# A change to a kernel

A Trainium2 kernel in raw Bass. Each change is traced through the code before it is run; then its result is given, and at the end why.

## The inputs

From the reference program:

~~~python
kernel_name = 'mk_gnn_preln_d4_gnn_r16_098c9e'
~~~

The reference program's inputs, by name, type and shape:

~~~text
x: float32 [3125, 256]
src: int32 [103125]
dst: int32 [103125]
edge_weight: float32 [103125]
L0_gnn_W1: float32 [256, 256]
L0_gnn_W2: float32 [256, 256]
L0_gnn_b: float32 [256]
L1_gnn_W: float32 [256, 256]
L1_gnn_b: float32 [256]
L1_gnn_W1: float32 [256, 256]
L1_gnn_b1: float32 [256]
L1_gnn_W2: float32 [256, 256]
L1_gnn_b2: float32 [256]
L2_gnn_W0: float32 [256, 256]
L2_gnn_b0: float32 [256]
L2_gnn_W1: float32 [256, 256]
L2_gnn_b1: float32 [256]
L2_gnn_gamma: float32 [256]
L2_gnn_beta: float32 [256]
L3_gnn_W: float32 [256, 256]
L3_gnn_attn_l: float32 [4, 64]
L3_gnn_attn_r: float32 [4, 64]
~~~

## The kernel

This version passes the check below. Parts that the changes do not touch are left out, as marked.

~~~python
import concourse.bass as bass
from concourse import mybir
import math
from contextlib import ExitStack
F32 = mybir.dt.float32
I32 = mybir.dt.int32
BF16 = mybir.dt.bfloat16
F32R = mybir.dt.float32r
ALU = mybir.AluOpType
ACT = mybir.ActivationFunctionType
AX = mybir.AxisListType
P = 128
N = 3125
D = 256
NT = -(-N // P)
NP = NT * P
E = 103125
EC = -(-E // P)
EP = EC * P
SH = 64
WS = 3 * SH
SB = 8
G = 26
NG = EC // G
GS = 8
GR = 1
NGS = -(-EC // GS)
# ... lines 28 to 33 stand in the diff
TAIL = 24
KF = EP + EC
MANY = 256
LN_EPS = 1e-5
H = 4
HD = D // H
FW = HD + 1
def skewed(eng, n, main, late=None, begun=False):
    late = late or (lambda k, s, r: None)
    if not begun:
        main(0, 0, 0)
    with eng.Fori(0, (n - 1) // 2) as i:
        main(2 * i + 1, 1, i)
        late(2 * i, 0, i)
        main(2 * i + 2, 0, i + 1)
        late(2 * i + 1, 1, i)
    if n % 2 == 0:
        main(n - 1, 1, n // 2 - 1)
        late(n - 2, 0, n // 2 - 1)
        late(n - 1, 1, n // 2 - 1)
    else:
        late(n - 1, 0, n // 2)
def overlapped(eng, step):
    assert NT % 2
    m = NT // 2
    step((0, 0, 0), None)
    with eng.Fori(0, m - 1) as i:
        step((2 * i + 1, 1, i), (2 * i, 0))
        step((2 * i + 2, 0, i + 1), (2 * i + 1, 1))
    step((NT - 2, 1, m - 1), (NT - 3, 0))
    step((NT - 1, 0, m), (NT - 2, 1), last=True)
    step(None, (NT - 1, 0))
class Chain:
    def __init__(self, eng, sem):
        self.eng, self.sem, self.n, self.rounds = eng, sem, 0, 0
    def do(self, ins):
        self.n += 1
        ins.then_inc(self.sem, 1)
    def after(self):
        self.eng.wait_ge(self.sem, self.rounds + self.n)
    def run(self, n, per, tile):
        start = self.n
        def counted(k, s, r):
            self.n, self.rounds = start, k * per
            tile(k, s, r)
            assert self.n - start == per, self.n - start
        skewed(self.eng, n, counted)
        self.n, self.rounds = start + n * per, 0
class Shared:
    pass
def build(nc, x_in, src, dst, ew, iota, spot, dstg, vecs, cols, w0, w1, w2, w3, out):
    ctx = ExitStack()
    sems = {}
    def sem(name):
        if name not in sems:
            sems[name] = ctx.enter_context(nc.semaphore(name))
        return sems[name]
    with ctx:
        def sb(name, shape, dt=F32, c=ctx):
            return c.enter_context(nc.sbuf_tensor(name, shape, dt))
        table = nc.dram_tensor("table", [CELLS + EP, 2], F32)
        keyflat = nc.dram_tensor("keyflat", [KF + 2 * EP + TAIL * EC], F32)
        counts = nc.dram_tensor("counts", [NT, P, NT, P], F32)
        counts_b = nc.dram_tensor("counts_b", [NT, P, NT, P], BF16)
        counts_t = nc.dram_tensor("counts_t", [NT, P, NT, P], BF16)
        x1 = nc.dram_tensor("x_kept", [P, NT, D], F32)
        psum = ctx.enter_context(nc.psum_tensor("psum", [P, 8, 512], F32))
        xs = sb("xs", [P, NT, D])
        hx = sb("hx", [P, NT, D + 1])
        ident = sb("ident", [P, P])
        rso = sb("rso", [P, NT])
        dinv = sb("dinv", [P, NT])
        stats = sb("stats", [P, NT, 6])
        mv = sb("mv", [P, NT, 2])
        rstd = sb("rstd", [P, NT])
        shift = sb("shift", [P, NT])
        eps = sb("eps", [P, 1])
        shared = Shared()
        shared.most = sb("most", [P, 1])
        def layernorm_stats(ch):
# ... lines 114 to 127 left out
        shared.psum, shared.xs = psum, xs
# ... lines 129 to 142 left out
def phase_edges_and_l0(nc, sem, sb, a):
    psum, xs, hx, ident, rso, dinv = a.psum, a.xs, a.hx, a.ident, a.rso, a.dinv
# ... lines 145 to 149 left out
    with ctx:
# ... lines 151 to 163 left out
        tk = buf("tk", [P, 2, NT, P, 2])
        zero = tk[:, 1, :, :, :].rearrange("p j d c -> p (j d c)")
# ... lines 166 to 169 left out
        wt = region[:, 2, :].rearrange("p (j s) -> p j s", j=NT)
# ... lines 171 to 180 left out
        wl1, hhi, wsp, dstg = pieces(tk[:, 0, :, :, :].rearrange("p j d c -> p (j d c)"), (F32, 4, D),
# ... lines 182 to 201 left out
        hk = buf("hk", [P, D])
# ... lines 203 to 213 left out
        g1 = buf("g1", [P, D])
# ... lines 215 to 225 left out
        pL = psum[:, 5:8, :]
# ... lines 227 to 233 left out
        def _(eng):
# ... lines 235 to 262 left out
            def load(k, s, r):
# ... lines 264 to 267 left out
                eng.wait_ge(sem("wt"), k + 1)
# ... lines 269 to 275 left out
                for n, (lo, hi) in enumerate(((0, 12), (12, NT))):
                    eng.dma_start(tk[:, s, lo:hi, :, :].rearrange("p j d c -> p (j d c)"),
                                  tz[bass.ds(k, 1), :, 2 * P * lo:2 * P * hi].rearrange("a p c -> (a p) c"))\
                       .then_inc(sem(f"tk{s}{n}"), 16)
# ... lines 280 to 283 left out
        def _(eng):
# ... lines 285 to 295 left out
            do(eng.affine_select(out=ident[:, :], in_=ident[:, :], compare_op=ALU.not_equal, fill=1.0,
# ... lines 297 to 303 left out
            for g in range(NGS):
# ... lines 305 to 310 left out
                elif g == late:
# ... lines 312 to 324 left out
        def _(eng):
# ... lines 326 to 450 left out
            do(eng.tensor_copy(wsp[:, 1, :], ewt[:, :]))
            after()
            do(eng.tensor_tensor(wsp[:, 2, :], ewt[:, :], wsp[:, 1, :], ALU.subtract))
            after()
            eng.wait_ge(sem("io2"), 1)
            def onehot(g, s, r):
                cols = lambda t: t[:, bass.ds(G * g, G)].unsqueeze(1)
                if not (isinstance(g, int) and g == 0):
                    eng.wait_ge(sem("hfree"), g)
                eng.tensor_tensor(hlo[:, s, :, :], cols(lob).to_broadcast([P, P, G]), io2, ALU.is_equal).then_inc(sem("hot"), 1)
                do(eng.tensor_tensor(hhi[:, s, 0, :, :], cols(hib).to_broadcast([P, NT, G]), io2[:, 0:NT, :], ALU.is_equal))
                after()
                for n in range(3):
                    eng.tensor_tensor(hhi[:, s, 1 + n, :, :], hhi[:, s, 0, :, :], cols(wsp[:, n, :]).to_broadcast([P, NT, G]),
                                      ALU.mult).then_inc(sem("hot"), 1)
            ch.run(NG, 1, onehot)
            eng.wait_ge(sem("ldx"), 32)
            a.layernorm_stats(ch)
            a.aggregate_stats(ch)
            eng.wait_ge(sem("deg"), 1)
            php = ph.rearrange("p (a n) -> p a n", a=4)
            do(eng.tensor_scalar(od2[:, 0, :], php[:, 0, :], 1.0, None, ALU.max))
            do(eng.tensor_scalar(od3[:, 1, :], php[:, 1, :], 1.0, None, ALU.add))
            after()
            for n in range(2, 4):
                do(eng.tensor_tensor(od3[:, 1, :], od3[:, 1, :], php[:, n, :], ALU.add))
                after()
            do(eng.tensor_scalar(od2[:, 1, :], od3[:, 1, :], 1e-30, None, ALU.max))
            after()
            eng.sem_inc(sem("stat"), 1)
            eng.wait_ge(sem("stat_r"), 3)
            do(eng.reciprocal(rso[:, :], od3[:, 0, :]))
            do(eng.tensor_scalar(gm[:, :], od2[:, 1, :], 1e-30, None, ALU.is_gt))
            do(eng.reciprocal(dinv[:, :], od2[:, 0, :]))
            do(eng.reciprocal(rstd[:, :], shift[:, :]))
            after()
            do(eng.tensor_tensor(dinv[:, :], dinv[:, :], gm[:, :], ALU.mult))
            do(eng.scalar_tensor_tensor(out=shift[:, :], in0=mv[:, :, 0], scalar=-1.0, in1=rstd[:, :], op0=ALU.mult, op1=ALU.mult))
            after()
            do(eng.tensor_tensor(od3[:, 0, :], rstd[:, :], rso[:, :], ALU.mult))
            do(eng.tensor_tensor(od3[:, 1, :], shift[:, :], rso[:, :], ALU.mult))
            do(eng.memset(hx[:, :, D:D + 1], 1.0))
            after()
            eng.sem_inc(sem("scaled"), 1)
            eng.wait_ge(sem("fold"), 1)
            do(eng.tensor_copy(wz[:, :, :].rearrange("p c o -> p (c o)"), pwz))
            do(eng.tensor_tensor(bz[:, :], pbz, col[:, 2:4], ALU.add))
            after()
            eng.sem_inc(sem("tv"), 14)
            for c in range(2, QB):
                dedupe(c)
            do(eng.tensor_reduce(a.most[:, :], valT[:, :, 0], AX.X, ALU.max))
            do(eng.memset(acc[:, :, :], 0.0))
            after()
            eng.sem_inc(sem("ab"), 2)
            eng.sem_inc(sem("af"), 3)
            ch2 = Chain(eng, sem("dve2"))
            begun = ch.n
            def step(cur, prev, last=False):
                row = lambda t, k: t[:, bass.ds(k, 1), :].rearrange("p a d -> p (a d)")
                def lift(n):
                    j, z = prev
                    if n < 12:
                        part, more = acc[:, n % 2, 512 * (n // 2):512 * (n // 2) + 512], pL[:, n % 3, :]
                    else:
                        part, more = acc[:, :, 3072:NP], pL[:, 0, 0:2 * P].rearrange("p (o s) -> p o s", o=2)
                    eng.wait_ge(sem("ag"), 13 * j + n + 2)
                    eng.tensor_tensor(part, part, more, ALU.add).then_inc(sem("af"), 1)
                def itself(w):
                    eng.tensor_tensor(w, w, ident[:, :], ALU.add).then_inc(sem("diag"), 1)
                def own():
                    j, z = prev
                    ch2.n, ch2.rounds = 0, j
                    eng.wait_ge(sem("g1"), j + 1)
                    ch2.do(eng.tensor_tensor(row(xs, j), row(xs, j), bc[:, 1, :], ALU.add))
                    ch2.after()
                def fill(*chunks):
                    if last:
                        for n in chunks:
                            lift(n)
# ... lines 531 to 536 stand in the diff
                    one = lambda t: t[:, bass.ds(k, 1)]
                    eng.wait_ge(sem("q"), k + 1)
                    eng.wait_ge(sem("abfree"), k + 1)
                    do(eng.tensor_scalar(q[:, :], pq[:, 0:D], one(rso), None, ALU.mult))
                    do(eng.tensor_scalar(msk[:, :], pq[:, D:D + 1], 0.0, None, ALU.is_gt))
                    after()
                    eng.wait_ge(sem("hk"), k + 1)
                    do(eng.tensor_tensor(ab[:, 0, :], q[:, :], hk[:, :], ALU.add))
                    after()
                    eng.tensor_tensor(ab[:, 1, :], q[:, :], hk[:, :], ALU.mult).then_inc(sem("ab"), 1)
# ... lines 547 to 553 stand in the diff
                if cur:
                    eng.wait_ge(sem("e"), k + 1)
                    do(eng.scalar_tensor_tensor(out=e1[:, :], in0=pe, scalar=msk[:, :], in1=bc[:, 0, :], op0=ALU.mult, op1=ALU.add))
                    after()
                    do(eng.scalar_tensor_tensor(out=e2[:, :], in0=e1[:, :], scalar=0.01, in1=e1[:, :], op0=ALU.mult, op1=ALU.max))
# ... lines 559 to 565 stand in the diff
                    do(eng.reciprocal(nrm[:, 3:4], nrm[:, 2:3]))
                    after()
                    do(eng.scalar_tensor_tensor(out=row(xs, k), in0=e2[:, :], scalar=nrm[:, 3:4], in1=row(xs, k),
                                                op0=ALU.mult, op1=ALU.add))
                    after()
                    eng.sem_inc(sem("pass"), 1)
                    do(eng.bn_stats(st1[:, :], row(xs, k)))
                    after()
                    eng.sem_inc(sem("pass"), 1)
# ... lines 575 to 581 stand in the diff
                    do(eng.tensor_tensor(ln1[:, 2:3], ln1[:, 1:2], one(dinv), ALU.mult))
                    after()
                    do(eng.scalar_tensor_tensor(out=ln1[:, 3:4], in0=mv1[:, 0:1], scalar=-1.0, in1=ln1[:, 2:3],
# ... lines 585 to 591 stand in the diff
            overlapped(eng, step)
        @block.scalar
        def _(eng):
            kf = lambda t: t.rearrange("(p c) -> p c", p=P)
            eng.wait_ge(sem("pool"), 4)
            for d in (keyflat[0:EP], keyflat[KF + EP:KF + 2 * EP]):
                eng.dma_start(kf(d), sent).then_inc(sem("flat"), 16)
            for d, w in ((keyflat[EP:KF], 1), (keyflat[KF + 2 * EP:KF + 2 * EP + TAIL * EC], TAIL)):
                eng.dma_start(d.rearrange("(p c) -> p c", p=w), sent[0:w, :]).then_inc(sem("flat"), 16)
            eng.wait_ge(sem("key"), 1)
            eng.dma_start(kf(keyflat[KF:KF + EP]), key).then_inc(sem("flat"), 16)
            eng.wait_ge(sem("flat"), 80)
            blocks = blocks_of(eng)
            def windows(c):
                s, e = c % 2, c * P * P
                cut = lambda t, off: t[off:off + P * P].rearrange("(p e) -> p e", e=P)
                def window(t, off):
                    base = t[bass.ds(off, P)]
                    return bass.AP(tensor=base.tensor, offset=base.offset, ap=[[P, P], [1, P + SH - 1]])
                if c > 1:
                    eng.wait_ge(sem("cols"), c - 1)
                eng.dma_start(kb[:, s, :], cut(keyflat, KF + e)).then_inc(sem(f"base{s}"), 16)
                eng.dma_start(ewb[:, s, :], cut(a.ew, e)).then_inc(sem(f"base{s}"), 16)
                with eng.Fori(0, blocks) as b:
                    eng.wait_ge(sem(f"free{s}"), (c // 2) * blocks + b + 1)
                    for to, t, off in ((win[:, s, 0, :], keyflat, SH * b + (KF + e + 1)),
                                       (win[:, s, 1, :], keyflat, (KF + e - SH) - SH * b),
                                       (ewin[:, s, :], a.ew, SH * b + (e + 1))):
                        eng.dma_start(to[:, 0:P + SH - 1], window(t, off)).then_inc(sem(f"win{s}"), 16)
                    eng.wait_ge(sem(f"base{s}"), 32 * (c // 2) + 32)
                    eng.activation(kbp[:, s, :], kb[:, s, :], ACT.Copy)
                    eng.wait_ge(sem(f"win{s}"), 48 * ((c // 2) * blocks + b) + 48)
                    eng.activation(ewp[:, s, 0:P + SH - 1], ewin[:, s, 0:P + SH - 1], ACT.Copy).then_inc(sem(f"inp{s}"), 1)
            windows(0)
            windows(1)
            eng.wait_ge(sem("ldm"), 64)
            eng.activation(io2, io[:, :].unsqueeze(2).to_broadcast([P, P, G]), ACT.Copy).then_inc(sem("io2"), 1)
            eng.wait_ge(sem("stat"), 1)
            eng.activation(od3[:, 0, :], od2[:, 0, :], ACT.Sqrt).then_inc(sem("stat_r"), 1)
            eng.activation(shift[:, :], mv[:, :, 1], ACT.Sqrt, bias=eps[:, :]).then_inc(sem("stat_r"), 1)
            eng.wait_ge(sem("stat_r"), 2)
            eng.activation(od2[:, 0, :], od2[:, 1, :], ACT.Sqrt).then_inc(sem("stat_r"), 1)
            eng.sem_inc(sem("ct"), 2)
            eng.sem_inc(sem("wt"), 2)
            eng.wait_ge(sem("scaled"), 1)
            for t in range(NT):
                eng.activation(hx[:, t, 0:D], xs[:, t, :], ACT.Relu, bias=od3[:, 1, t:t + 1], scale=od3[:, 0, t:t + 1])\
                   .then_inc(sem("u"), 1)
            eng.wait_ge(sem("tv"), 14)
            for c in range(2, QB):
                windows(c)
            eng.sem_inc(sem("abfree"), 1)
            def take(k, g):
                w = min(4, NT - 4 * g)
                eng.wait_ge(sem("tc"), 7 * k + g + 1)
                if g == 0 and not (isinstance(k, int) and k == 0):
                    eng.wait_ge(sem("cs_out"), 16 * k)
                eng.activation(cs[:, 4 * g:4 * g + w, :].rearrange("p j d -> p (j d)"), pC[:, g % 3, 0:w * P], ACT.Copy)\
                   .then_inc(sem("tv"), 1)
            def normal(k, to):
                eng.wait_ge(sem("ss"), k + 1)
                eng.activation(nrm[:, 1:2], nrm[:, 0:1], ACT.Sqrt).then_inc(sem("root"), 1)
                eng.wait_ge(sem("var1"), k + 1)
                eng.activation(ln1[:, 0:1], mv1[:, 1:2], ACT.Sqrt, bias=eps[:, :]).then_inc(sem("sd1"), 1)
                eng.wait_ge(sem("ln1"), k + 1)
                eng.sem_inc(sem("pass"), 1)
                eng.activation(to[:, :], xs[:, bass.ds(k, 1), :].rearrange("p a d -> p (a d)"), ACT.Relu,
                               bias=ln1[:, 3:4], scale=ln1[:, 2:3]).then_inc(sem("g1"), 1)
            def step(cur, prev, last=False):
                if not cur:
                    return
                k, s, r = cur
# ... lines 664 to 676 stand in the diff
                eng.wait_ge(sem("ab"), k + 2)
                eng.activation(hk[:, :], xs[:, bass.ds(k, 1), :].rearrange("p a d -> p (a d)"), ACT.Relu,
                               bias=one(shift), scale=one(rstd)).then_inc(sem("hk"), 1)
                if prev:
                    eng.wait_ge(sem("ct_out"), 16 * k)
                eng.activation(ct, tk[:, s, :, :, 0], ACT.Copy).then_inc(sem("ct"), 1)
                eng.wait_ge(sem("ct"), k + 3)
                eng.sem_inc(sem("pass"), 1)
                eng.dma_start(counts_t[:, :, bass.ds(k, 1), :].rearrange("j p k s -> p (j k) s"), ct).then_inc(sem("ct_out"), 16)
                eng.wait_ge(sem("abt"), k + 1)
                eng.activation(abT[:, :, :].rearrange("p c n -> p (c n)"), pab, ACT.Copy).then_inc(sem("abfree"), 1)
                if prev:
                    eng.wait_ge(sem("cb_out"), 16 * k)
                eng.activation(cb, cs, ACT.Copy).then_inc(sem("cb"), 1)
                eng.wait_ge(sem("cb"), k + 1)
                eng.sem_inc(sem("pass"), 1)
                eng.dma_start(counts_b[bass.ds(k, 1), :, :, :].rearrange("a p j d -> (a p) j d"), cb).then_inc(sem("cb_out"), 16)
                if last:
                    normal(k, hk)
                else:
                    for g in range(3):
                        take(k + 1, g)
            for g in range(3):
                take(0, g)
            overlapped(eng, step)
        @block.tensor
        def _(eng):
            mm = lambda o, l, r_, st, sp: eng.matmul(o, l, r_, start=st, stop=sp, skip_group_check=True)
            eng.wait_ge(sem("const"), 1)
            eng.wait_ge(sem("run"), 1)
            eng.transpose(pg[0:1, 0:P], st[:, 5:6], ident[:, :]).then_inc(sem("run_t"), 1)
            blocks = blocks_of(eng)
            def dedupe(c):
                def zeros(st, sp):
                    return [mm(t, identb[:, :], zbb[:, :], st, sp) for t in (pF, pB, pW)]
                def same(m, b):
                    eng.wait_ge(sem("eq"), 8 * (c * blocks + b) + m + 1)
                    for f, p in ((0, pF), (1, pB)):
                        for h in range(SB * P // 512):
                            last = mm(p, identb[:, :], eq[:, m % 2, f, 512 * h:512 * h + 512], False, False)
                    last.then_inc(sem("ef"), 1)
                def weights(m, b):
                    eng.wait_ge(sem("we"), 8 * (c * blocks + b) + m + 3)
                    for h in range(SB * P // 512):
                        last = mm(pW, ident[:, :], wF[:, m % 2, 512 * h:512 * h + 512], False, False)
                    last.then_inc(sem("wf"), 1)
                first = zeros(True, False)
                if c == 0:
                    first[1].then_inc(sem("ef"), 2)
                    first[2].then_inc(sem("wf"), 2)
                with eng.Fori(0, blocks) as b:
                    same(0, b)
                    for m in range(1, SH // SB):
                        same(m, b)
                        weights(m - 1, b)
                    weights(SH // SB - 1, b)
                zeros(False, True)[2].then_inc(sem("sums"), 1)
                if c == 0:
                    eng.wait_ge(sem("run"), 2)
                    for i in range(2):
                        last = eng.transpose(pg[0:1, GR * NGS * i:GR * NGS * (i + 1)], gmm[:, i:i + 1], ident[0:GR * NGS, 0:GR * NGS])
                    last.then_inc(sem("run_t"), 1)
                eng.wait_ge(sem("red"), c + 1)
                for i in range(3):
                    last = eng.transpose(pt[:, i, :], red[:, i, :], ident[:, :])
                last.then_inc(sem("turned"), 1)
            dedupe(0)
            dedupe(1)
            mm(ph, identb[:, :], zbb[:, 0:4 * NT], True, False).then_inc(sem("hfree"), 1)
            def degrees(g, s, r):
                eng.wait_ge(sem("hot"), 4 * g + 4)
                for c in range(G):
                    last = mm(ph, hlo[:, s, :, c], hhi[:, s, :, :, c].rearrange("p a n -> p (a n)"), False, False)
                last.then_inc(sem("hfree"), 1)
            skewed(eng, NG, degrees)
            mm(ph, identb[:, :], zbb[:, 0:4 * NT], False, True).then_inc(sem("deg"), 1)
            eng.wait_ge(sem("ld3"), 96)
            for m in range(2):
                for c in range(2):
                    mm(pwz[:, m * D:(m + 1) * D], wl1[:, c, m * P:(m + 1) * P], wl1[:, 2 + c, :], c == 0, c == 1)
            for m in range(2):
                for c in range(2):
                    last = mm(pbz[:, m:m + 1], wl1[:, 2 + c, m * P:(m + 1) * P], col[:, c:c + 1], c == 0, c == 1)
            last.then_inc(sem("fold"), 1)
            for c in range(2, QB):
                dedupe(c)
            def turn(k, s, g):
                for j in range(4 * g, min(NT, 4 * g + 4)):
                    o = (j - 4 * g) * P
# ... lines 766 to 771 stand in the diff
                    for g in range(7):
                        eng.wait_ge(sem("tv"), 14 + 7 * k + g + 1)
                        for j in range(4 * g, min(NT, 4 * g + 4)):
                            if not prev:
                                eng.wait_ge(sem("u"), j + 1)
                            mul = mm(pq, cs[:, j, :], hx[:, j, :], j == 0, j == NT - 1)
                        if g == 0:
# ... lines 779 to 796 stand in the diff
                        mul = eng.transpose(pab[:, c * P:(c + 1) * P], ab[:, c // 2, (c % 2) * P:(c % 2 + 1) * P], ident[:, :])
                    mul.then_inc(sem("abt"), 1)
                def dense():
                    eng.wait_ge(sem("abfree"), k + 2)
# ... lines 801 to 820 stand in the diff
                        turn(k + 1, 1 - s, g)
            eng.sem_inc(sem("ag"), 1)
            eng.wait_ge(sem("cols"), QB)
            eng.wait_ge(sem("tk00"), 16)
            for g in range(3):
                turn(0, 0, g)
            overlapped(eng, step)
def phase_l12(nc, sem, sb, a, f):
    psum, xs, hx, ident = a.psum, a.xs, a.hx, a.ident
    flat2 = lambda t: t.rearrange("p a d -> p (a d)")
    with ExitStack() as ctx:
        def buf(name, shape, dt=F32):
            return sb(name, shape, dt, ctx)
        s_ = lambda n: sem("l2_" + n)
        JC, NB, LAG = 5, 3, 3
        NQ = -(-NT // 4)
        tiles = lambda g: range(4 * g, min(NT, 4 * g + 4))
        real = lambda g: min(N, (4 * g + 4) * P) - 4 * g * P
        first = lambda g: min(4 * g, 3 * g + 4)
        batch = lambda g: range(first(g), first(g + 1))
        filled = lambda g: slice(first(g) * P, min(N, first(g + 1) * P))
        assert first(NQ) == NT
        rows = lambda t: min(P, N - t * P)
        m_ = lambda n: sem("m_" + n)
        acc, wz, wo, bz, dinv = a.acc, a.wz, a.wo, a.bz, a.dinv
        NM = -(-NT // 4)
        pairs_of = lambda n: [(i, range(4 * n + 2 * i, min(NT, 4 * n + 2 * i + 2))) for i in range((len(tiles(n)) + 1) // 2)]
        wide = lambda n: len(tiles(n)) * P
        part = lambda n: slice(4 * n * P, 4 * n * P + wide(n))
        over = lambda two: slice(two.start * P, two.stop * P)
        done2 = lambda n: min((NT + 1) // 2, 2 * n + 2)
        zT = buf("l1zT", [P, 2, 2, 4 * P])
        pS, pZ, pD, pA, pz = psum[:, 0, :], psum[:, 1:3, :], psum[:, 3:5, :], psum[:, 5, :], psum[:, 6:8, :]
        more = buf("l2m", [P, NB, 2, 4, JC, P], BF16)
        ca = [more[:, n, 0, :, :, :] for n in range(NB)]
        cb = [more[:, n, 1, :, :, :] for n in range(NB)]
        both = buf("l2both", [P, 2, 4, JC, P], F32R)
        zr = buf("l2z", [P, 2, NT, D], F32R)
        zz = buf("l2zz", [P, 2, 2 * D])
        hT = acc
        yT = hx[:, :, :].rearrange("p t d -> p (t d)")[:, 0:2 * NP].rearrange("p (o s) -> p o s", o=2)
        h3 = zT[:, :, :, :].rearrange("p a b n -> p (a b n)").rearrange("p (r d) -> p r d", d=D)
        NH = h3.shape[1]
        w = buf("l2w", [P, 4, D])
        col = buf("l2col", [P, 10])
        b1 = buf("l2b1", [P, D])
        sd, rs, sh = (buf("l2" + n, [P, NT]) for n in ("sd", "rs", "sh"))
        st2, mv2, sd2, A, B = buf("l2st", [P, 2, NQ, 6]), buf("l2mv", [P, 2, 2]), buf("l2sd2", [P, 2]), buf("l2A", [P, 2]), buf("l2B", [P, 2])
        w3, at, prod = buf("l3w", [P, 2, D + 2 * H]), buf("l3at", [P, 2, D]), buf("l3prod", [P, 2, D])
        h3T = buf("l3hT", [P, 2, 2, P])
        b0c, gamma, beta = col[:, 4:6], col[:, 6:8], col[:, 8:10]
        pY = [psum[:, 4 + 2 * u:6 + 2 * u, :] for u in range(2)]
        pX = [psum[:, 2 * u:2 * u + 2, :] for u in range(2)]
        pT3, pF = psum[:, 4:6, 0:D], psum[:, 6:8, 0:D + 2 * H]
        block = ctx.enter_context(nc.Block())
        @block.sync
        def _(eng):
            eng.dma_start(w[:, :, :], a.w2.rearrange("(c p) o -> p c o", p=P)).then_inc(s_("par"), 16)
            eng.dma_start(b1[:, :], a.vecs[3:4, :].to_broadcast([P, D])).then_inc(s_("par"), 16)
            eng.dma_start(col[:, :], a.cols).then_inc(s_("par"), 16)
            for n in range(NQ * JC):
                g, j0 = n // JC, JC * (n % JC)
                nt = len(batch(g))
                if n >= NB:
                    eng.wait_ge(s_("sum"), n - NB + 1)
                for t, d in ((ca, a.counts_b), (cb, a.counts_t)):
                    eng.dma_start(t[n % NB][:, 0:nt, :, :].rearrange("p k j d -> p k (j d)"),
                                  d.ap()[first(g):first(g) + nt, :, j0:j0 + JC, :].rearrange("k p j d -> p k (j d)"))\
                       .then_inc(s_(f"c{n % NB}"), 16)
                if n == 2 * NB:
                    eng.wait_ge(m_("x"), (NT + 1) // 2)
                    eng.dma_start(a.x1.ap(), xs[:, :, :]).then_inc(s_("kept"), 16)
                if n == NB:
                    eng.dma_start(w3[:, :, 0:D], a.w3.rearrange("(c p) o -> p c o", p=P)).then_inc(s_("par3"), 16)
                    for i in range(2):
                        eng.dma_start(at[:, i, :], a.vecs[6 + i:7 + i, :].to_broadcast([P, D])).then_inc(s_("par3"), 16)
        @block.gpsimd
        def _(eng):
            eng.wait_ge(s_("edge"), 1)
            eng.partition_all_reduce(f.edges[:, :], f.edge[:, :], P, bass.bass_isa.ReduceOp.max).then_inc(s_("edges"), 1)
# ... lines 901 to 974 left out
        def _(eng):
            mm = lambda o, l, r_, st, sp: eng.matmul(o, l, r_, start=st, stop=sp, skip_group_check=True)
# ... lines 977 to 982 left out
            def hidden(n):
                for m in range(2):
                    if n:
                        eng.wait_ge(m_("h"), 2 * (n - 1) + m + 1)
                    for c in range(2):
                        if m == 0:
                            eng.wait_ge(m_("y"), 2 * n + c + 1)
                        last = mm(pZ[:, m, 0:wide(n)], wz[:, c, m * P:(m + 1) * P], acc[:, c, part(n)], c == 0, c == 1)
                    last.then_inc(m_("Z"), 1)
            def final(n):
                eng.wait_ge(m_("h"), 2 * n + 2)
                for i, two in pairs_of(n):
                    if n:
                        eng.wait_ge(m_("x"), 2 * (n - 1) + i + 1)
                    for q, t in enumerate(two):
                        for c in range(2):
                            last = mm(pD[:, i, q * D:(q + 1) * D], zT[:, n % 2, c, (2 * i + q) * P:(2 * i + q + 1) * P], wo[:, c, :], c == 0, c == 1)
# ... lines 1000 to 1008 left out
            def neighbour(n, i, two):
# ... lines 1010 to 1012 left out
                for q, t in enumerate(two):
                    for c in range(2):
                        last = mm(pz[:, i, q * D:(q + 1) * D], hT[:, c, t * P:(t + 1) * P], w[:, 2 + c, :], c == 0, c == 1)
# ... lines 1016 to 1033 left out
            for n in range(NQ * JC):
# ... lines 1035 to 1037 left out
                if n % JC == 0:
                    if g > 1:
                        eng.wait_ge(s_("y"), 2 * (g - 1))
                    for o in range(2):
                        for c in range(2):
                            mm(out[:, o, 0:cols], w[:, c, o * P:(o + 1) * P], hT[:, c, first(g) * P:first(g) * P + cols], c == 0, False)
# ... lines 1044 to 1046 left out
                for j in range(JC):
                    blk = both[:, n % 2, 0:len(batch(g)), j, :]
                    for o in range(2):
                        for i in range(2):
                            last = mm(out[:, o, 0:cols], zr[:, i, j0 + j, o * P:(o + 1) * P], blk, False, j0 + j == NT - 1 and i == 1)
# ... lines 1052 to 1069 left out
            def product(t):
# ... lines 1071 to 1073 left out
                for c in range(2):
                    last = mm(pF[:, t % 2, :], h3T[:, t % 2, c, :], w3[:, c, :], c == 0, c == 1)
# ... lines 1076 to 1088 left out
        def _(eng):
# ... lines 1090 to 1123 left out
            def take(n):
                for i, two in pairs_of(n):
                    eng.wait_ge(m_("NB"), 2 * n + i + 1)
                    if n:
                        eng.wait_ge(m_("low"), 2 * (n - 1) + i + 1)
                    eng.tensor_tensor(zz[:, i, 0:len(two) * D].rearrange("p (t d) -> p t d", d=D), pz[:, i, 0:len(two) * D].rearrange("p (t d) -> p t d", d=D),
                                      b1[:, :].unsqueeze(1).to_broadcast([P, len(two), D]), ALU.add).then_inc(m_("z"), 1)
# ... lines 1131 to 1136 left out
            for n in range(NM + 3):
                if n == 3:
                    eng.wait_ge(s_("par"), 48)
                if n > 2:
                    take(n - 3)
# ... lines 1142 to 1247 left out
def l2_exact(nc, sem, sb, a, f):
    psum, xs, hx, ident = a.psum, a.xs, a.hx, a.ident
    flat2 = lambda t: t.rearrange("p a d -> p (a d)")
    with ExitStack() as ctx:
# ... lines 1252 to 1344 left out
        def _(eng):
            mm = lambda o, l, r_, st, sp: eng.matmul(o, l, r_, start=st, stop=sp, skip_group_check=True)
# ... lines 1347 to 1353 left out
            def neighbour(t):
# ... lines 1355 to 1357 left out
                for c in range(2):
                    last = mm(pz[:, t % 2, :], hT[:, c, t * P:(t + 1) * P], w[:, 2 + c, :], c == 0, c == 1)
# ... lines 1360 to 1366 left out
            for n in range(NQ * JC):
# ... lines 1368 to 1370 left out
                if n % JC == 0:
                    if g > 1:
                        eng.wait_ge(s_("y"), 2 * (g - 1))
                    for o in range(2):
                        for c in range(2):
                            mm(out[:, o, 0:cols], w[:, c, o * P:(o + 1) * P], hT[:, c, 4 * g * P:4 * g * P + cols], c == 0, False)
# ... lines 1377 to 1379 left out
                for j in range(JC):
                    nt = len(tiles(g))
                    blk = ca[:, n % NB, 0:nt, j, :] if nt > 1 else ca[:, n % NB, 0, j, 0:cols]
                    for o in range(2):
                        last = mm(out[:, o, 0:cols], hx[:, j0 + j, o * P:(o + 1) * P], blk, False, j0 + j == NT - 1)
# ... lines 1385 to 1402 left out
            def product(t):
# ... lines 1404 to 1406 left out
                for c in range(2):
                    last = mm(pF[:, t % 2, :], h3T[:, t % 2, c, :], w3[:, c, :], c == 0, c == 1)
# ... lines 1409 to 1421 left out
        def _(eng):
# ... lines 1423 to 1442 left out
            def take(t):
                eng.wait_ge(s_("Z"), t + 1)
                eng.tensor_tensor(hx[:, t, 0:D], pz[:, t % 2, :], b1[:, :], ALU.add).then_inc(s_("z"), 1)
            eng.wait_ge(s_("par"), 48)
            for t in range(NT):
                eng.wait_ge(s_("T"), t + 1)
                eng.tensor_copy(hT[:, :, t * P:(t + 1) * P], pA[:, t % 2, :].rearrange("p (c n) -> p c n", c=2)).then_inc(s_("hT"), 1)
                if t:
                    take(t - 1)
                if t in (14, 20):
                    add((t - 14) // 6)
            take(NT - 1)
# ... lines 1455 to 1587 left out
    def sem(name):
        if name not in sems:
            sems[name] = ctx.enter_context(nc.semaphore(name))
        return sems[name]
# ... lines 1592 to 1600 left out
    def sem(name):
        if name not in sems:
            sems[name] = left.pop()
        return sems[name]
    return sem
def l3_fast(nc, sem, sb, a, f, out):
    psum, xs, hx, ident = a.psum, a.xs, a.hx, a.ident
# ... lines 1608 to 1610 left out
    with ExitStack() as ctx:
# ... lines 1612 to 1762 left out
        def _(eng):
# ... lines 1764 to 1786 left out
            for p, (i, r) in enumerate(PASSES):
# ... lines 1788 to 1791 left out
                for k in range(NT):
# ... lines 1793 to 1799 left out
                    elif p == 0:
# ... lines 1801 to 1843 left out
def l3_general(nc, sem, sb, a, ftx, sc, sc02, rr):
    psum, hx, ident = a.psum, a.hx, a.ident
# ... lines 1846 to 1928 left out
    with ExitStack() as ctx:
# ... lines 1930 to 1942 left out
        def _(eng):
            def head(h, u, i):
# ... lines 1945 to 1948 left out
                def load(cur, prev):
                    if cur:
                        k, s, half = cur
# ... lines 1952 to 1957 left out
        def _(eng):
            def head(h, u, i):
                def step(cur, prev):
                    if cur:
                        k, s, half = cur
                        eng.wait_ge(s_(f"rb{u}"), 32 * i + 32)
                        eng.wait_ge(s_("mm"), NT * h + k + (4 if isinstance(k, int) else 1))
                        eng.activation(t4[:, s, :], rb[:, u, 0, :], ACT.Identity,
                                       bias=flat2(sc[:, bass.ds(k, 1), bass.ds(h, 1)])).then_inc(s_("t1"), 1)
                    if prev:
                        k, s, half = prev
# ... lines 1969 to 1973 left out
        def _(eng):
            eng.sem_inc(s_("ev"), 2)
            eng.sem_inc(s_("pm"), 2)
            def head(h, u, i):
                def step(cur, prev):
                    if cur:
                        k, s, half = cur
# ... lines 1981 to 1984 left out
                    if prev:
                        k, s, half = prev
# ... lines 1987 to 1993 left out
                eng.wait_ge(s_("mm"), NT * h + NT + 4)
# ... lines 1995 to 2010 left out
        def _(eng):
            eng.sem_inc(s_("mm"), 4)
            def head(h, u, i):
                def step(cur, prev):
                    if cur:
                        k, s, half = cur
# ... lines 2017 to 2023 left out
                        last.then_inc(s_("mm"), 1)
# ... lines 2025 to 2053 left out
~~~

## The check

Each version is built for the chip and then run in the instruction-level simulator with its race detector on. The run must end, and the outputs must be finite and agree with the reference within bounds. A version can fail by a data race, a semaphore race, a deadlock, NaN or inf, wrong values, a read of memory that it has not written, or a refusal by the build. The simulator fills memory that was never written with NaN and refuses most reads of bytes that still belong to an earlier tile. The race detector takes semaphore waits and drains, with what follows from them, as order. Queue order serves between TensorE's matmuls and transposes, except in the row-tile case below; on another engine it does not order a compute instruction's write after an earlier compute instruction's read, whatever the distance. It also counts as data races, when nothing orders them, two engines on one PSUM bank and 32-partition quadrant, reads included; two matmuls from different row tiles of one tiling mode into one bank and quadrant; and two Pool instructions in which different Q7 cores both read or both write the same 16 partitions, the cores being counted from each operand's start partition. A wait on an engine's compute instruction covers its earlier compute instructions. Most reads of SBUF or PSUM bytes last written under another tensor's name are refused, padding included.

## Change 1, to the kernel above

~~~diff
--- before.py
+++ after.py
@@ -28,6 +28,7 @@
 GROWS = -(-GR * NGS // 8) * 8
 QB = -(-EC // P)
 FIRST_CODE, LATER_CODE = 28, 112
+EARLY = 6
 assert NG * G == EC and P % GS == 0 and SH % SB == 0
 LONG = 8
 CELLS = NP * NP
@@ -531,6 +532,8 @@
                 if prev and cur:
                     eng.wait_ge(sem("wt"), prev[0] + 3)
                     itself(row(wt, prev[0]))
+                    for n in range(EARLY):
+                        lift(n)
                 if cur:
                     k, s, r = cur
                     ch.n, ch.rounds = begun, 13 * k
@@ -547,7 +550,7 @@
                 if last:
                     itself(tk[:, s, k, :, 1])
                 if prev:
-                    for n in range(5 if last else 13):
+                    for n in range(EARLY if cur else 0, EARLY + 2 if last else 13):
                         lift(n)
                 if prev and not last:
                     own()
@@ -559,7 +562,7 @@
                     after()
                     eng.tensor_tensor_reduce(out=sq[:, :], in0=e2[:, :], in1=e2[:, :], scale=1.0, scalar=0.0,
                                              op0=ALU.mult, op1=ALU.add, accum_out=nrm[:, 0:1]).then_inc(sem("ss"), 1)
-                    fill(5, 6)
+                    fill(8, 9)
                     eng.wait_ge(sem("root"), k + 1)
                     do(eng.tensor_scalar(nrm[:, 2:3], nrm[:, 1:2], 1e-12, None, ALU.max))
                     after()
@@ -575,7 +578,7 @@
                     do(eng.bn_aggr(mv1[:, :], st1[:, :]))
                     after()
                     eng.sem_inc(sem("var1"), 1)
-                    fill(7, 8)
+                    fill(10)
                     eng.wait_ge(sem("sd1"), k + 1)
                     do(eng.reciprocal(ln1[:, 1:2], ln1[:, 0:1]))
                     after()
@@ -585,7 +588,7 @@
                                                 op0=ALU.mult, op1=ALU.mult))
                     after()
                     eng.sem_inc(sem("ln1"), 1)
-                    fill(9, 10, 11, 12)
+                    fill(11, 12)
                     assert ch.n == begun + 13, ch.n - begun
                 if last:
                     own()
@@ -664,13 +667,10 @@
                 one = lambda t: t[:, bass.ds(k, 1)]
                 if prev:
                     normal(prev[0], g1)
-                take(k, 3)
-                take(k, 4)
-                if prev:
                     eng.wait_ge(sem("ag"), 13 * prev[0] + 1)
                     eng.activation(wt, tk[:, prev[1], :, :, 1], ACT.Copy).then_inc(sem("wt"), 1)
-                take(k, 5)
-                take(k, 6)
+                for g in range(3, 7):
+                    take(k, g)
                 eng.wait_ge(sem("tv"), 14 + 7 * k + 7)
                 eng.sem_inc(sem("pass"), 1)
                 eng.dma_start(counts[bass.ds(k, 1), :, :, :].rearrange("a p j d -> (a p) j d"), cs).then_inc(sem("cs_out"), 16)
@@ -766,6 +766,17 @@
                     last = eng.transpose(pC[:, g % 3, o:o + P], tk[:, s, j, :, 0], ident[:, :])
                 last.then_inc(sem("tc"), 1)
             def step(cur, prev, last=False):
+                def gathered(chunks):
+                    j, z = prev
+                    of, g = (wt, g1) if cur else (tk[:, 0, :, :, 1], hk)
+                    for n in chunks:
+                        eng.wait_ge(sem("af"), 13 * j + max(n + 1, 3))
+                        if n < 12:
+                            mul = mm(pL[:, n % 3, :], g[:, n % 2 * P:n % 2 * P + P], of[:, 4 * (n // 2):4 * (n // 2) + 4, :], True, True)
+                        else:
+                            for o in range(2):
+                                mul = mm(pL[:, 0, o * P:o * P + P], g[:, o * P:o * P + P], of[:, NT - 1, :], True, True)
+                        mul.then_inc(sem("ag"), 1)
                 if cur:
                     k, s, r = cur
                     eng.wait_ge(sem("ab"), k + 1)
@@ -779,18 +790,12 @@
                             eng.wait_ge(sem(f"tk{s}1"), 16 * r + 16)
                         if g + 3 < 7:
                             turn(k, s, g + 3)
+                        if prev and g in (3, 4, 5):
+                            if g == 3:
+                                eng.wait_ge(sem("g1"), prev[0] + 1)
+                                eng.wait_ge(sem("diag"), prev[0] + 1)
+                            gathered(range(2 * g - 6, 2 * g - 4))
                     mul.then_inc(sem("q"), 1)
-                def gathered(chunks):
-                    j, z = prev
-                    of, g = (wt, g1) if cur else (tk[:, 0, :, :, 1], hk)
-                    for n in chunks:
-                        eng.wait_ge(sem("af"), 13 * j + max(n + 1, 3))
-                        if n < 12:
-                            mul = mm(pL[:, n % 3, :], g[:, n % 2 * P:n % 2 * P + P], of[:, 4 * (n // 2):4 * (n // 2) + 4, :], True, True)
-                        else:
-                            for o in range(2):
-                                mul = mm(pL[:, 0, o * P:o * P + P], g[:, o * P:o * P + P], of[:, NT - 1, :], True, True)
-                        mul.then_inc(sem("ag"), 1)
                 def turn_ab():
                     eng.wait_ge(sem("ab"), k + 3)
                     for c in range(4):
@@ -801,20 +806,19 @@
                     for c in range(4):
                         mul = eng.matmul(pe, abT[:, c, :], wl0[:, c, :], start=c == 0, stop=c == 3)
                     mul.then_inc(sem("e"), 1)
-                if prev:
+                if not cur:
                     eng.wait_ge(sem("g1"), prev[0] + 1)
                     eng.wait_ge(sem("diag"), prev[0] + 1)
-                if not cur:
                     gathered(range(13))
                     return
                 if prev:
-                    gathered(range(0, 3))
+                    gathered(range(EARLY, EARLY + 3))
                 turn_ab()
                 if prev:
-                    gathered(range(3, 5))
+                    gathered(range(EARLY + 3, EARLY + 5))
                 dense()
                 if prev:
-                    gathered(range(5, 13))
+                    gathered(range(EARLY + 5, 13))
                 if not last:
                     eng.wait_ge(sem(f"tk{1 - s}0"), 16 * (r + s) + 16)
                     for g in range(3):
~~~

### Trace

1. Hunks in order.
 - `EARLY = 6` is new.
 - Vector `step`: after `itself(row(wt, prev[0]))`, lifts 0..5 are added (`acc`, `pL` banks 5-7, `ag`, `af`).
 - Vector: the later lift range becomes 6..12, or 6,7 in the last step, or 0..12 in the drain step.
 - Vector last-step fills become (8,9), (10), (11,12).
 - Scalar: the `wt` copy (`ag`, `wt`) moves before `take(k, 3..6)`.
 - Tensor: `gathered` is defined at the top of `step`. Chunks 0..5 run inside the `pq` loop at g = 3, 4, 5, with the `g1` and `diag` waits at g = 3. The later chunks become 6..8, 9..10 and 11..12, and the common wait is kept only for `not cur`.

2. Chunk coverage. On Tensor, `range(2 * g - 6, 2 * g - 4)` gives 0,1 at g=3, 2,3 at g=4 and 4,5 at g=5. Then come 6,7,8, then 9,10, then 11,12: thirteen in order. On Vector a middle step lifts 0..5, then 6..12. In the last step (k=24, prev 23) it lifts 0..5, 6,7, 8,9, 10, 11,12. In the drain step `EARLY if cur else 0` gives 0 and `last` is false, so 0..12 run. Each chunk is lifted once, and the operands and shapes are the old ones. The local `g` inside `gathered` is separate from the loop's `g`.

3. Counters `ag` and `af`. `ag` starts with 1, so after chunk n of j it is 13j+n+2, which is exactly what `lift` waits for. `af` starts at 3, so after lift n it is 13j+n+4. Chunk n waits for 13j+max(n+1,3). For n=3 that is 13j+4, which is lift 0, the previous reader of slot 0. For n=12 it is 13j+13, lift 9, also slot 0. For n=0,1,2 it is 13j+3, meaning all thirteen lifts of j-1. Every rewrite of a `pL` bank therefore follows its reader. The two engines never share a bank in time, which is the guard the Trainium skill's PSUM page asks for.

4. Can the early lifts stall Tensor before it issues the chunks? Take k=1, prev=(0,0).
 - Scalar: `normal(0, g1)` needs `ss`, `var1`, `ln1` ≥ 1, all from Vector step 0. Then `ag` ≥ 1 is met by the initial increment, and the copy brings `wt` to 3.
 - Vector: `wt` ≥ 3 passes, `itself` makes `diag` 1, and lift 0 waits for `ag` ≥ 2.
 - Tensor: g=0..2 use takes 0..2, issued by Scalar at the end of step 0. Turns 3, 4, 5 follow at g=0, 1, 2, so `tc` reaches 7+6. Take 3 needs `tc` ≥ 7+4. At g=3, `tv` ≥ 14+7+4 comes from take 3.
 - Turn 6 is issued, and `g1` ≥ 1 and `diag` ≥ 1 hold. Chunks 0,1 need `af` ≥ 3, chunks 2,3 need up to 4, and chunks 4,5 need up to 6.
 - Lifts 0..2 answer directly. Nothing in this stretch needs Vector's `q` or `ab` of step 1.

5. Middle step, k=10, prev 9. The Scalar copy waits for `ag` ≥ 118, which is 1 + 13·9: all chunks of j=8, gathered in Tensor step 9. That step does not need Scalar's step-10 copy, so moving it ahead of take 3 makes no cycle.
 - Tensor then finishes g=6, increments `q`, and issues chunks 6,7,8, which need lifts 3,4,5, all in the early group.
 - `turn_ab` waits for `ab` ≥ 13. Vector reaches that after lift 5, `q` ≥ 11, `abfree` ≥ 11 and `hk` ≥ 11. The `hk` activation needs `ab` ≥ 12 from step 9, and its preceding wait `tv` ≥ 91 is Scalar's own take 6.
 - Chunks 9,10 need lifts 6,7, which Vector issues after `ab`; their data already exists.
 - `dense` needs `abfree` ≥ 12 from the Scalar copy after `abt`. Chunks 11,12 need lifts 8,9. Lift 12 waits for chunk 12, and Tensor no longer waits on Vector beyond lift 9. No cycle.

6. Last step. Vector issues lifts 6,7 and then waits for `e`. Tensor's chunks 9,10 need exactly lifts 6 and 7, so `dense` is reached and `e` arrives. `fill(8, 9)` and `fill(10)` read chunks issued before `dense`. Chunks 11,12 need lifts 8 and 9, given by the first fill; `fill(11, 12)` then completes. A bound of EARLY+1 would have blocked here, but `EARLY + 2` suffices. Scalar's `normal(k, hk)` needs `ss`, `var1` and `ln1`, all signalled before `fill(11, 12)`.

7. Is `g1` rewritten while Tensor still reads it? `normal(prev)` comes before the `ag` wait on Scalar. It waits for `ln1` ≥ prev+1, which Vector signals in step prev after all thirteen lifts of prev-1. The last of those waited for the last gather, so the order exists. In the last step, where fills trail `ln1`, the target is `hk`, not `g1`, and Vector's reads of `hk` precede `ln1` through the chain.

8. `wt` and `diag`. The Scalar rewrite follows `ag` ≥ 13·prev+1, so no gather still reads it. Vector's `itself` waits for `wt` ≥ prev+3, and initial 2 plus prev+1 copies match. Tensor's `diag` wait is still ahead of chunk 0. At the end `diag` is 24 from the `wt` rows plus 1 from `itself(tk[...])` = 25, which the drain step awaits.

9. `acc` read and written by the same Vector lift in successive steps: DVE order alone is not enough. Lift n of j+1 waits for a chunk that itself followed `af` ≥ 13(j+1)+3, so every lift of j has completed. This closes for the early lifts too.

10. Does an open accumulation in `pq` suffer from `start=True` gathers in the middle? The first-matmul clear covers only its own bank, and `pL` is banks 5 to 7. The lines placing `pq`, `pC`, `pab` and `pe` are left out. In the printed earlier code, though, chunks 0..2 wrote all three `pL` banks right after `q`, with no wait for Vector's reads of `pq`. A shared bank would have collided there, so `pq` lies outside them. `pC` turns likewise preceded takes while lifts ran. `pab` and `pe` keep the same slot pattern: 9,10 and 11,12 fall on slots 0,1 and 2,0.

11. `cs` and `tk`. Takes 3..6 still follow their own `tc`, and the matmuls still wait for `tv`. The load for k needs `wt` ≥ k+1, the copy for k-2, made in Scalar step k-1. Tensor waits for tile k's first half at the end of its step k-1, and Scalar's step k-1 copy needs only older gathers, so this does not loop. The remaining load waits are left out.

12. `own` stays after the lifts and waits for `g1` ≥ j+1, so Scalar has read that `xs` row. Chain counts are untouched: the lifts use `af`, and `ch.n == begun + 13` still holds.

13. Weighing: no failing order was found. The riskiest new access is the early gather into `pL` between the `pq` matmuls, with Vector blocked on it. It is closed by `eng.wait_ge(sem("af"), 13 * j + max(n + 1, 3))` together with lifts 0..5 sitting ahead of the `q` wait. What remains uncertain is the omitted bank and load lines. The forecast is a pass.

Verdict before the run: it passes the check (chance of passing: 91 in 100).

### Result

The version passed the check. It also gave the right result on a Trainium2 chip.

## Why change 1 passed

A near version read memory that it had not written, or went out of bounds:

~~~text
RuntimeError: Attempt to read data for psum tensor psum (id: 1) accessed memory that's partially uninitialized
~~~

From that version to this one:

~~~diff
--- before.py
+++ after.py
@@ -791,5 +791,5 @@
                         if g + 3 < 7:
                             turn(k, s, g + 3)
-                        elif prev and g in (3, 4, 5):
+                        if prev and g in (3, 4, 5):
                             if g == 3:
                                 eng.wait_ge(sem("g1"), prev[0] + 1)
~~~

The easiest place to break is the count that stands in for chunk identity. `lift(n)` waits only for `ag` ≥ 13j+n+2, so it trusts that Tensor has issued every chunk from 0 in order. The line `if prev and g in (3, 4, 5):`, a separate `if`, keeps this true: g = 3, 4, 5 issue chunks 0,1, then 2,3, then 4,5, and g = 3 also takes the `g1` and `diag` waits.

In the near version that line was an `elif` under `if g + 3 < 7`. At g = 3, 6 < 7 holds, so `turn` ran and the branch was skipped. Chunks 0 and 1 and both waits vanished. At j = 0 chunk 2 then came first, passed `af` ≥ 3, wrote `pL[:, 2, :]` and raised `ag` from 1 to 2. Lift 0 accepted that 2 and read `pL[:, 0, :]`, which no gather had written. The message names `psum` as partially uninitialized; that lift 0 is the reader is likely, as the message names no instruction.

The order also holds without a cycle. The `wt` copy now precedes `take(k, 3)`, and lifts 0..5 precede the `q` wait, so chunks 3 to 8 find lifts 0 to 5 already on Vector's queue. The deciding rule comes from the code's own counts; that unwritten PSUM is refused comes from the message.

The trace in hindsight. The forecast was right. Steps 2, 3 and 4 decided it: chunks in order, `ag` and `af` counts that match them, and no stall before `q`. Recounted: 118, 91 and 13 in step 5, `tc` 7+6 in step 4, and 24 and 25 for `diag` in step 8 all stand. Step 10 inferred the places of `pq`, `pC`, `pab` and `pe` from left-out lines, and step 11 left the remaining load waits open; the pass settles both for the simulator, and the chip run gave the right result. The trace listed the chunks of each g, which is the check that the near version fails, but did not remark that the branch must stay apart from the `turn` condition.

To carry over. When work is slotted into another loop and a counting semaphore stands for chunk numbers, list the chunks each trip really issues, including how the new branch combines with the neighbouring condition, and match each count to the chunk and bank its reader expects.
